# A change to a kernel

A Trainium2 kernel in raw Bass. Each change is traced through the code before it is run; then its result is given, and at the end why.

## The inputs

From the reference program:

~~~python
kernel_name = 'mk_vit_tower_d2_tok_img1024_r4_a0db8c'
~~~

The reference program's inputs, by name, type and shape:

~~~text
x: float32 [16, 3, 96, 96]
L0_tok_W_lin: float32 [256, 768]
L0_tok_b_lin: float32 [256]
L0_tok_class_token: float32 [1, 1, 256]
L0_tok_position_embeddings: float32 [1, 37, 256]
L0_attn_norm1_w: float32 [256]
L0_attn_norm2_w: float32 [256]
L0_attn_g_wq: float32 [256, 256]
L0_attn_g_kv_down: float32 [256, 64]
L0_attn_g_k_up: float32 [64, 64]
L0_attn_g_v_up: float32 [64, 64]
L0_attn_g_wo: float32 [256, 256]
L0_attn_l_wq: float32 [256, 256]
L0_attn_l_wk: float32 [256, 64]
L0_attn_l_wv: float32 [256, 64]
L0_attn_l_wo: float32 [256, 256]
L0_ffn_gate_w: float32 [32, 256]
L0_ffn_gate_bias: float32 [32]
L0_ffn_expert_gate: float32 [32, 128, 256]
L0_ffn_expert_up: float32 [32, 128, 256]
L0_ffn_expert_down: float32 [32, 256, 128]
L0_ffn_shared_gate: float32 [256, 256]
L0_ffn_shared_up: float32 [256, 256]
L0_ffn_shared_down: float32 [256, 256]
L1_attn_qkv_w: float32 [768, 256]
L1_attn_qkv_b: float32 [768]
L1_attn_out_w: float32 [256, 256]
L1_attn_out_b: float32 [256]
L1_ffn_w1: float32 [1024, 256]
L1_ffn_b1: float32 [1024]
L1_ffn_w2: float32 [256, 1024]
L1_ffn_b2: float32 [256]
~~~

## The kernel

This version passes the check below. Parts that the changes do not touch are left out, as marked.

~~~python
from contextlib import ExitStack
import concourse.bass as bass
from concourse import mybir
B = 16
PATCH, GRID = 16, 6
S = GRID * GRID + 1
T = B * S
D = 256
P = 128
C = D // P
KT = 3 * PATCH * PATCH // P
HEADS, KVH, HD = 16, 4, 16
LAT = 64
HALF = T // 2
HB = B // 2
PAIRS = B // 2
EP = 64
ROWS = 64 + S
TP = 640
# ... lines 20 to 23 left out
EXPERTS, TOPK, GROUPS, PER_GROUP = 32, 8, 4, 8
# ... lines 25 to 28 left out
TT = 5
FF = 1024
FC = FF // P
DVE_CHUNKS, ACT_CHUNKS, POOL_CHUNKS = (4, 5), 4, (6, 7)
ROUTED_SCALING = 2.5
LN_EPS, RMS_EPS = 1e-5, 1e-6
# ... lines 35 to 40 stand in the diff
WPIECES, VPIECES = 8, 8
WPIECE, VPIECE = C * FF // WPIECES, PAIRS * HEADS * 2 * (HD + 1) // VPIECES
# ... lines 43 to 46 left out
def _columns(table, widths):
    at = 0
# ... lines 49 to 60 left out
def program(nc, x, w_lin, consts, consts_bf, vecs, g_wq, g_down, g_k, g_v, g_wo, l_wq, l_wk, l_wv, l_wo,
# ... lines 62 to 64 left out
    with ExitStack() as ctx:
        def sb(name, shape, dt=f32):
            return ctx.enter_context(nc.sbuf_tensor(name, shape, dt))
        def sem(name):
            return ctx.enter_context(nc.semaphore(name))
# ... lines 70 to 76 left out
        wq_sb = [sb(f"wq_sb{a}", [P, C, D]) for a in range(2)]
# ... lines 78 to 80 left out
        lk_sb = sb("lk_sb", [P, C, P])
        lv_sb = sb("lv_sb", [P, C, KVH * HD])
        V4 = B * KVH * VP
        OT = C * T
# ... lines 85 to 88 left out
        w1_sb = sb("w1_sb", [P, C * FF])
        w2_sb = sb("w2_sb", [P, FC * D])
        w1q = sb("w1q", [P, C, FF], bf16)
        w2q = sb("w2q", [P, FC, D], bf16)
        posb = sb("posb", [P, C, S])
# ... lines 94 to 104 stand in the diff
        km = sb("km", [P, C, 4, TP])
        PAIRCOLS = C * 4 * 2 * S
# ... lines 107 to 110 left out
        v4 = region[:, OT:OT + V4].rearrange("p (i h g d) -> p i h g d", i=B, h=KVH, g=2)
# ... lines 112 to 117 left out
        sq2 = sb("sq2", [P, 2, HALF])
        rs = sb("rs", [P, 2, HALF])
        rs2 = sb("rs2", [P, 2, HALF])
# ... lines 121 to 149 left out
        wb = sb("wb", [P, NRING, T])
        pairs_r = split_all[:, 0:P]
# ... lines 152 to 157 stand in the diff
        pk = sb("pk", [P, 4])
        pk1 = sb("pk1", [1, 4])
        scale = sb("scale", [P, 4])
# ... lines 161 to 163 left out
        b2s = sb("b2s", [P, C])
        eps = sb("eps", [P, 4])
        spare = sb("spare", [P, 16])
        rc = sb("rc", [P, G4 * S])
        psum = ctx.enter_context(nc.psum_tensor("psum", [P, 8, 512], f32))
        ps = [psum[:, i, :] for i in range(8)]
        def const(name, rows=P):
            a, b = CONST_COLS[name]
            return cst[0:rows, a:b]
        def vector(name):
            a, b = VEC_COLS[name]
            return vec[:, a:b]
        ident_bf = cstb[:, 0:P]
        causal_bf = cstb[:, P:P + S]
        def half(hf):
            return slice(hf * HALF, (hf + 1) * HALF)
# ... lines 180 to 183 left out
        s_attn_w = [sem(f"attention_weights_loaded{a}") for a in range(2)]
        s_wo_w = sem("output_weights_loaded")
        s_ffw = sem("ffn_weights_loaded")
        s_moe_w = sem("router_and_last_attention_weights_loaded")
        s_ring = [sem(f"expert_loaded{i}") for i in range(NRING)]
        s_init = sem("buffers_initialised")
        s_vz = sem("zeros_and_ones_beside_the_values_ready")
        s_zero = sem("zeros_for_warming_up")
        s_tok = sem("embedding_summed")
        s_h = sem("stream_ready")
        s_mean = sem("mean_summed")
        s_cent = sem("tokens_centred")
        s_sq = sem("squares_ready")
        s_var = sem("variance_summed")
# ... lines 198 to 203 stand in the diff
        s_latv = sem("latent_copied")
        s_proj = sem("qk_projected")
        s_qcp = sem("qk_copied")
        s_swap = sem("qk_rows_exchanged")
# ... lines 208 to 211 left out
        s_qms = sem("qk_mean_square_summed")
        s_qars = sem("qk_table_rsqrt_ready")
# ... lines 214 to 217 left out
        s_vps = sem("values_projected")
        s_v = sem("values_copied")
# ... lines 220 to 278 left out
        NPROJ = 3 * 2
        def cent_count(n, hf):
            return 2 * {0: 0, 2: 1, 3: 2, 4: 3}[n] + hf + 1
# ... lines 282 to 294 left out
        def _(sp):
# ... lines 296 to 343 left out
            for hf in range(2):
                sp.wait_ge(s_fin, 2 * hf + 1)
                sp.dma_start(out[:, 0, half(hf)], x0[:, 0, half(hf)]).then_inc(s_out, 16)
            sp.wait_ge(s_out, 64)
        @block.gpsimd
        def _(pool):
# ... lines 350 to 370 stand in the diff
                    pool.wait_ge(s_rope, n + 1)
                    if n >= 2:
# ... lines 373 to 376 left out
                    pool.wait_ge(s_qars, n + 1)
# ... lines 378 to 380 left out
            def link(ins):
                own[0] += 1
                ins.then_inc(s_pool_own, 1)
                pool.wait_ge(s_pool_own, own[0])
            def layer_norm_stream(hf):
# ... lines 386 to 388 left out
                link(nc.gpsimd.tensor_tensor(t, t, y, ALU.mult))
                link(nc.gpsimd.tensor_scalar(t, t, -0.5, 1.5, ALU.mult, ALU.add))
                link(nc.gpsimd.tensor_tensor(t, t, y, ALU.mult))
# ... lines 392 to 403 stand in the diff
                nc.gpsimd.tensor_tensor(wl[i], ring[i], wh[i].bitcast(f32), ALU.subtract)\
                    .then_inc(s_wsl, 1)
# ... lines 406 to 413 left out
            def quantise_piece(k):
                w, wq_ = ((w1_sb, w1q), (w2_sb, w2q))[k // WPIECES]
                cols = slice(k % WPIECES * WPIECE, (k % WPIECES + 1) * WPIECE)
                nc.gpsimd.tensor_scalar(w[:, cols], w[:, cols], inv[:, k // WPIECES:k // WPIECES + 1], ROUND,
                                        ALU.mult, ALU.add).then_inc(s_wqt, 1)
                pool.wait_ge(s_wqt, k + 1)
                nc.gpsimd.tensor_scalar(wq_[:].rearrange("p c n -> p (c n)")[:, cols], w[:, cols], 1.0, -ROUND,
                                        ALU.mult, ALU.add).then_inc(s_wq, 1)
            def clear_piece(k):
                cols = slice(k * VPIECE, (k + 1) * VPIECE)
                nc.gpsimd.memset(region[:, cols], 0.0).then_inc(s_vz, 1)
            for u in range(NRING, UNITS):
# ... lines 426 to 434 left out
                elif k == 2 * WPIECES + VPIECES:
                    pool.wait_ge(s_vz, 1 + VPIECES)
                    pool.wait_ge(s_wsl, u + 1)
                    for b in range(2):
                        nc.gpsimd.memset(v16[64 * b:64 * b + S, :, :, b, HD:HD + 1], 1.0).then_inc(s_vz, 1)
                    pool.wait_ge(s_vz, VZ)
# ... lines 441 to 456 left out
        def _(act_e):
            own = [0]
            def link(ins):
                own[0] += 1
                ins.then_inc(s_act_own, 1)
                act_e.wait_ge(s_act_own, own[0])
# ... lines 463 to 467 left out
            for k in range(LEAD, KT):
                act_e.dma_start(w_lin_sb[:, k, :], w_lin[:, k, :]).then_inc(s_x[k], 16)
# ... lines 470 to 496 stand in the diff
                nc.scalar.activation(ars0[:, half(hf)], ps[2 + hf][:, 0:HALF], ACT.Abs_reciprocal_sqrt,
                                     bias=eps[:, 0:1]).then_inc(s_ars, 1)
# ... lines 499 to 501 left out
            def key_variants(a, hf):
                act_e.wait_ge(s_qk, a * NPROJ + QK_UNITS.index((2, hf)) + 1)
                if a == 1:
                    act_e.wait_ge(s_s, PAIRS)
                for g in range(ACT_VARIANTS):
                    ins = nc.scalar.activation(km[:, 0, g, half(hf)], sq[:, 0, half(hf)], ACT.Copy,
                                               scale=const("onehot4")[:, g:g + 1])
                ins.then_inc(s_km, 1)
            def qk_units(a):
                for u in range(NPROJ + 1):
                    n = a * NPROJ + u
                    if a == 0 and u < 2:
# ... lines 514 to 519 stand in the diff
                            act_e.wait_ge(s_swap, n - 1)
                        nc.scalar.activation(qcopy[:, u % 2, :], ps[4 + 2 * (u % 2)][:, 0:HALF], ACT.Copy)\
                            .then_inc(s_qcp, 1)
                        nc.scalar.activation(sq2[:, u % 2, :], ps[4 + 2 * (u % 2)][:, 0:HALF], ACT.Square)\
                            .then_inc(s_qsq, 1)
                    if u >= 1:
                        m = n - 1
# ... lines 527 to 539 stand in the diff
                for c in range(C):
                    dst = ot[:, c, 4 * g * S:4 * (g + 1) * S].rearrange("p (i s) -> p i s", i=4)
                    ins = nc.scalar.activation(dst, src[:, :, 64 * c:64 * c + S], ACT.Identity,
                                               bias=vector("qkv_b")[:, 4 + c:5 + c])
                ins.then_inc(s_ot, 1)
            def last_key_variants(p):
                if p >= 2:
                    act_e.wait_ge(s_sq_s, p - 1)
                for g in range(4):
# ... lines 549 to 556 stand in the diff
                                               ps[2 + j][rows, :].rearrange("p (i h d) -> p i h d", i=HB, h=KVH),
                                               ACT.Copy)
# ... lines 559 to 566 stand in the diff
                        n = a * PAIRS + p
                        act_e.wait_ge(s_s, n + 1)
                        if n >= 2:
                            act_e.wait_ge(s_o, n - 1)
                        sb0 = score_bank(a, p)
                        nc.scalar.activation(e[0:ROWS, p % 2, 0:EC].rearrange("p (k n) -> p k n", k=2),
                                             psum[0:ROWS, sb0:sb0 + 2, 0:HALFPOS * S], ACT.Exp,
                                             scale=HD ** -0.5 * (0.25 if a < 2 else 1.0)).then_inc(s_e, 1)
                    if a == 2 and p >= 4 and p % 2 == 0:
                        outputs_copied((p - 4) // 2)
# ... lines 577 to 590 stand in the diff
                    act_e.wait_ge(s_down, 2 * (u - NRING + 1))
# ... lines 592 to 595 left out
                high_part(i, i, 0, False)
# ... lines 597 to 603 stand in the diff
                .then_inc(s_sig, 1)
            load_table(ACT.Silu)
            def expert_unit(n, j, gate, bank=4):
                act_e.wait_ge(s_g, n + 1)
                nc.scalar.activation(gate, ps[bank][:, 0:HALF], ACT.Silu).then_inc(s_sg, 1)
                act_e.wait_ge(s_act, n + 1)
                nc.scalar.activation(ah[:, j, :], act[:, j, :], ACT.Copy).then_inc(s_ah, 1)
# ... lines 611 to 631 left out
            for hf in range(2):
                for m in range(C):
                    ins = nc.scalar.activation(h[:, m, half(hf)], ps[2 * m + hf][:, 0:HALF], ACT.Copy)
                ins.then_inc(s_h, 1)
            norm(3)
            load_table(ACT.Exp)
            for hf in range(2):
                for c in range(C):
                    act_e.wait_ge(s_qkps, 4 * hf + c + 1)
                    nc.scalar.activation(qt[:, c, half(hf)], ps[4 + 2 * c + hf][:, 0:HALF], ACT.Identity,
                                         bias=vector("qkv_b")[:, c:c + 1]).then_inc(s_qkev, 1)
            for b in range(4):
# ... lines 644 to 654 left out
                ins.then_inc(s_v, 1)
# ... lines 656 to 659 left out
            for ch in range(FC):
                act_e.wait_ge(s_f1, ch + 1)
                bank = 4 + 2 * (ch % 2)
                nc.scalar.activation(hid[:, ch, :].rearrange("p (h t) -> p h t", h=2), psum[:, bank:bank + 2, 0:HALF],
                                     ACT.Gelu, bias=b1s[:, ch:ch + 1], scale=sxw[:, 0:1]).then_inc(s_hid, 1)
# ... lines 665 to 668 left out
            for hf in range(2):
                act_e.wait_ge(s_fin, 2 * hf + 2)
                act_e.dma_start(out[:, 1, half(hf)], x0[:, 1, half(hf)]).then_inc(s_out, 16)
        @block.vector
        def _(dve):
            own = [0]
            def link(ins):
                own[0] += 1
                ins.then_inc(s_dve, 1)
                dve.wait_ge(s_dve, own[0])
            def bc(ap, dims):
                return ap.broadcast_to(dims)
            def centre(n):
                for hf in range(2):
                    dve.wait_ge(s_mean, cent_count(n, hf))
                    nc.vector.tensor_tensor(xc[:, :, half(hf)], h[:, :, half(hf)],
                                            bc(ps[hf][:, 0:HALF].unsqueeze(1), [P, C, HALF]), ALU.subtract)\
                        .then_inc(s_cent, 1)
            def norm_apply(n, count, eps_at=0, factor=1.0):
                for hf in range(2):
                    dve.wait_ge(s_ars, count + hf + 1)
                    t, y = nt[:, half(hf)], ars[:, half(hf)]
                    link(nc.vector.scalar_tensor_tensor(t, ps[2 + hf][:, 0:HALF], eps[:, eps_at:eps_at + 1], y,
# ... lines 692 to 700 stand in the diff
            def reduce_peaks(k, n, bank, count):
                dve.wait_ge(s_pkt, count)
                nc.vector.tensor_reduce(pk1[0:1, k:k + n], ps[bank][0:1, 0:n * P].rearrange("p (n c) -> p n c", n=n),
# ... lines 704 to 709 left out
            def qk_units(a):
                names = (("cos_g", "sin_g"), ("cos_l", "sin_l"))[a]
                cos, sin = (bc(const(x).unsqueeze(1), [P, HB, S]) for x in names)
                def images(ap):
# ... lines 714 to 719 stand in the diff
                        if n >= 2:
                            dve.wait_ge(s_rsum, n - 1)
                        nc.vector.tensor_tensor(images(rb[:, u % 2, :]), images(ps[b0 + 1][:, 0:HALF]), sin,
                                                ALU.mult)
                        dve.wait_ge(s_qsq, n + 1)
                        nc.vector.tensor_tensor(images(ra[:, u % 2, :]), images(ps[b0][:, 0:HALF]), cos,
                                                ALU.mult).then_inc(s_rope, 1)
                    if u >= 1:
# ... lines 728 to 734 stand in the diff
                        ins = nc.vector.scalar_tensor_tensor(dst, t, -3.0, rt[:, k, :], ALU.add, ALU.mult)
                        ins.then_inc(s_qk, 1)
                    if u >= 2 and QK_UNITS[u - 2][0] == 2:
                        hf = QK_UNITS[u - 2][1]
                        for g in range(ACT_VARIANTS, 4):
# ... lines 740 to 745 stand in the diff
                bank = ps[p % 2]
# ... lines 747 to 749 left out
                nc.vector.tensor_tensor(ot4[:, :, 2 * p * S:2 * (p + 1) * S].rearrange("p c (b s) -> p b c s", b=2),
                                        bank[:, 0:G4 * S].rearrange("p (b c s) -> p b c s", b=2, c=C),
                                        rc[:].rearrange("p (b c s) -> p b c s", b=2, c=C), ALU.mult).then_inc(s_on, 1)
            def normalise_outputs(p):
# ... lines 754 to 762 left out
                nc.vector.tensor_tensor(on[:, p % 2, :, :].rearrange("p b (h d) -> p h b d", h=HALFPOS),
# ... lines 764 to 769 stand in the diff
                                         ALU.add))
            for hf in range(2):
                dve.wait_ge(s_tok, hf + 1)
                for c in range(C):
                    ins = nc.vector.tensor_tensor(
                        h[:, c, half(hf)].rearrange("p (b s) -> p b s", s=S),
                        ps[2 * c + hf][:, 0:HALF].rearrange("p (b s) -> p b s", s=S),
                        bc(posb[:, c, :].unsqueeze(1), [P, HB, S]), ALU.add)
                ins.then_inc(s_h, 1)
# ... lines 779 to 792 stand in the diff
                        dve.wait_ge(s_x0s, hf + 1)
                    for m in range(C):
                        ins = nc.vector.tensor_tensor((x0, tmp)[a][:, m, half(hf)], x0[:, m, half(hf)],
                                                      ps[4 + 2 * m + hf][:, 0:HALF], ALU.add)
                    if a == 0:
                        ins.then_inc(s_x0, 1)
                    else:
# ... lines 800 to 810 stand in the diff
                                        ALU.subtract).then_inc(s_xs, 1)
            scales_of(0, 2, 7, 1).then_inc(s_sc, 1)
            def shared_product(n, j):
                dve.wait_ge(s_sg, n + 1)
                dve.wait_ge(s_u, n + 1)
                nc.vector.tensor_tensor(act[:, j, :], sg[:, j, :], ps[5 + 2 * j][:, 0:HALF], ALU.mult).then_inc(s_act, 1)
            dve.wait_ge(s_sig, 1)
            bias = bc(vector("gate_bias").unsqueeze(1), [P, TT, EXPERTS])
# ... lines 819 to 860 left out
            def expert_unit(n, j, gate, weight):
                dve.wait_ge(s_sg, n + 1)
                nc.vector.tensor_tensor(gu[:, j, :], gate, weight, ALU.mult).then_inc(s_mulc, 1)
                dve.wait_ge(s_u, n + 1)
                dve.wait_ge(s_mulc, n + (1 - 2 * SHARED))
                nc.vector.tensor_tensor(act[:, j, :], gu[:, j, :], ps[5][:, 0:HALF], ALU.mult).then_inc(s_act, 1)
# ... lines 867 to 878 left out
            for u in range(UNITS - UNITS % NRING, UNITS):
                dve.wait_ge(s_wb[u % NRING], u // NRING * 16)
# ... lines 881 to 887 stand in the diff
                    nc.vector.tensor_scalar(kt[:, c, half(hf)], ps[2 * c + hf][:, 0:HALF],
                                            vector("qkv_b")[:, 2 + c:3 + c], None, ALU.add).then_inc(s_kev, 1)
            nc.vector.tensor_copy(pairs_r, const("pairs")).then_inc(s_kmr, 1)
# ... lines 891 to 910 left out
            for hf in range(2):
                dve.wait_ge(s_wo, 4 + hf + 1)
                for m in range(C):
                    ins = nc.vector.scalar_tensor_tensor(h[:, m, half(hf)], ps[4 + 2 * m + hf][:, 0:HALF],
                                                         vector("out_b")[:, m:m + 1], h[:, m, half(hf)],
# ... lines 916 to 923 stand in the diff
            scales_of(2, 1, 7, 2).then_inc(s_sc, 1)
            dve.wait_ge(s_sc, 2)
            link(nc.vector.tensor_scalar(xn[:, :, 0:T], xn[:, :, 0:T], inv[:, 2:3], ROUND, ALU.mult, ALU.add))
            nc.vector.tensor_scalar(xq[:], xn[:, :, 0:T], -ROUND, None, ALU.add).then_inc(s_xq, 1)
            nc.vector.tensor_tensor(sxw[:, 0:1], scale[:, 0:1], scale[:, 2:3], ALU.mult).then_inc(s_sc, 1)
            dve.wait_ge(s_sc, 3)
            nc.vector.tensor_scalar(b1s[:], vector("b1"), sxw[:, 0:1], None, ALU.mult).then_inc(s_sc, 1)
# ... lines 931 to 938 left out
            nc.vector.tensor_tensor(sxw[:, 1:2], scale[:, 1:2], scale[:, 3:4], ALU.mult).then_inc(s_sc, 1)
# ... lines 940 to 943 left out
            for ch in (*DVE_CHUNKS, *range(ACT_CHUNKS)):
                if ch < ACT_CHUNKS:
                    dve.wait_ge(s_hs, ch + 1)
                nc.vector.tensor_scalar(hidq[:, ch, :], hid[:, ch, :], -ROUND, None, ALU.add).then_inc(s_hq, 1)
# ... lines 948 to 954 stand in the diff
                for m in range(C):
                    ins = nc.vector.scalar_tensor_tensor(x0[:, m, half(hf)], ps[2 * m + hf][:, 0:HALF], sxw[:, 1:2],
                                                         x0[:, m, half(hf)], ALU.mult, ALU.add)
                    ins.then_inc(s_fin, 1)
        @block.tensor
        def _(pe):
            def mm(out_, lhsT, rhs, start, stop):
                return nc.tensor.matmul(out_, lhsT, rhs, start=start, stop=stop, skip_group_check=True)
# ... lines 963 to 988 stand in the diff
                for c in range(C):
                    ins = mm(ps[2 + hf][0:LAT, 0:HALF], down_sb[:, c, :], xn[:, c, half(hf)], c == 0, c == C - 1)
                ins.then_inc(s_lat, 1)
            def qk_units(a):
                for u in range(NPROJ + 1):
                    n = a * NPROJ + u
                    if u < NPROJ:
# ... lines 996 to 1002 stand in the diff
                            pe.wait_ge(s_rope, n - 1)
                        bank = ps[4 + 2 * (u % 2)][:, 0:HALF]
                        if j == 2 and a == 0:
                            ins = mm(bank, gk_sb[:], latent[:, half(hf)], True, True)
# ... lines 1007 to 1024 stand in the diff
                if p >= 1:
                    pe.wait_ge(s_mx, p)
                for c in range(C):
                    cols = slice(c * 4 * S, (c + 1) * 4 * S)
                    for r in range(2):
                        rows = slice(64 * r, 64 * r + 64)
                        for b in range(2):
                            at = (2 * p + b) * S
# ... lines 1033 to 1035 left out
            def scores(a, p):
                n = a * PAIRS + p
                b0 = score_bank(a, p)
                if a < 2:
                    if p >= 2:
                        pe.wait_ge(s_e, n - 1)
                    for gp in range(2):
                        rows = slice(64 * gp, 64 * gp + 64)
# ... lines 1044 to 1102 left out
            def transposes(p):
# ... lines 1104 to 1107 left out
                for b in range(2):
                    at = ((p % 2) * 2 + b) * P
# ... lines 1110 to 1119 left out
            def project_out():
                for hf in range(2):
                    pe.wait_ge(s_ot, 2 * (hf + 1))
                    for m in range(C):
                        for c in range(C):
                            ins = mm(ps[4 + 2 * m + hf][:, 0:HALF], outw_sb[:, c, m * P:(m + 1) * P],
# ... lines 1126 to 1131 stand in the diff
                        for g in range(2):
                            out_ = ps[2 + j][64 * g:64 * g + 64, i * KVH * HD:(i + 1) * KVH * HD]
# ... lines 1134 to 1140 stand in the diff
                pe.wait_ge(s_km, 2 * a + hf + 1)
                pe.wait_ge(s_kmv, 2 * a + hf + 1)
            def attention(a):
                lead = 1 if a == 2 else 0
                for p in range(PAIRS + 2 + lead):
                    if a == 2 and p < PAIRS:
                        row_scores(p)
                    if a == 2 and p == lead:
                        pe.wait_ge(s_v, 8)
                    if a < 2 and p == PAIRS // 2:
                        half_ready(a, 1)
                    if 0 <= p - lead < PAIRS:
                        scores(a, p - lead)
                    if 0 <= p - lead - 1 < PAIRS:
                        if a < 2 and p == 1:
                            if a == 0:
                                keep_busy(3, ATTENTION_BUSY)
                            value_sums(a, 1)
                            pe.wait_ge(s_v, 2 * a + 1)
                            pe.wait_ge(s_qk, NPROJ * (a + 1))
                        if a < 2 and p == 1 + PAIRS // 2:
                            pe.wait_ge(s_v, 2 * a + 2)
                        if a < 2:
                            grouped_values(a, p - 1)
                        else:
                            weighted_values(p - 2)
                    if a == 2 and 0 <= p - lead - 2:
                        transposes(p - 3)
            def peak_rows(k, n, bank, count):
                pe.wait_ge(s_pk, count)
                for q in range(n):
                    ins = mm(ps[bank][0:1, q * P:(q + 1) * P], pk[:, k + q:k + q + 1], const("ident"), True, True)
                ins.then_inc(s_pkt, 1)
            def peak_broadcast(k, n, bank, count):
                pe.wait_ge(s_pk1, count)
                mm(ps[bank][:, 0:n], const("ones", 1), pk1[0:1, k:k + n], True, True).then_inc(s_pkb, 1)
            pe.wait_ge(s_zero, 1)
            keep_busy(7, START_BUSY, zeros[:, 0:P], zeros[:, 0:HALF])
            for k in range(KT):
                pe.wait_ge(s_x[k], 32)
                for hf in range(2):
                    for c in range(C):
                        ins = mm(ps[2 * c + hf][:, 0:HALF], w_lin_sb[:, k, c * P:(c + 1) * P],
# ... lines 1184 to 1197 stand in the diff
                half_ready(a, 0)
                attention(a)
# ... lines 1200 to 1203 left out
            def seed(m):
                for hf in range(2):
                    mm(ps[2 * m + hf][:, 0:HALF], const("ident"), h[:, m, half(hf)], True, False)
# ... lines 1207 to 1216 stand in the diff
            ins.then_inc(s_log, 1)
            def three(out_, parts_w, parts_x, start, stop):
# ... lines 1219 to 1222 left out
            def up_sums(u, i, hf, bank=4, waits=None):
# ... lines 1224 to 1287 left out
                down_sums(u, i, 1)
            pe.wait_ge(s_down, 2 * UNITS)
# ... lines 1290 to 1296 stand in the diff
                        for k in range(C):
                            ins = mm(bank, qkv_sb[:, k, part * D + c * P:part * D + (c + 1) * P],
                                     xn[:, k, half(hf)], k == 0, k == C - 1)
                        ins.then_inc(s_qkps, 1)
            for b in range(4):
                pe.wait_ge(s_qkev, (1, 3, 2, 4)[b])
                for q in range(2):
                    for k in range(C):
                        for j in range(2):
                            at = (4 * b + 2 * q + j) * S
                            ins = mm(ps[4 + b][64 * j:64 * j + 64, q * D:(q + 1) * D],
                                     xn[:, k, at:at + 64], qkv_sb[:, k, 2 * D:3 * D], k == 0, k == C - 1)
                ins.then_inc(s_vps, 1)
            pe.wait_ge(s_kev, 4)
            pe.wait_ge(s_kmr, 1)
            pe.wait_ge(s_v, 6)
            pe.wait_ge(s_vz, VZ)
# ... lines 1314 to 1447 left out
~~~

## The check

Each version is built for the chip and then run in the instruction-level simulator with its race detector on. The run must end, and the outputs must be finite and agree with the reference within bounds. A version can fail by a data race, a semaphore race, a deadlock, NaN or inf, wrong values, a read of memory that it has not written, or a refusal by the build. The simulator fills memory that was never written with NaN and refuses most reads of bytes that still belong to an earlier tile.

## Change 1, to the kernel above

~~~diff
--- before.py
+++ after.py
@@ -35,6 +35,7 @@
 START_BUSY = 16
 BUSY = ((7, (0, 4, 14)), (0, (5, 0, 10)), (3, (5, 0, 8)), (7, (6, 4, 14)), (3, (5, 4, 10)))
 LEAD = 3
+STREAM_BUSY = 2
 ATTENTION_BUSY = 5
 QK_UNITS = ((0, 0), (1, 0), (2, 0), (2, 1), (0, 1), (1, 1))
 ACT_VARIANTS = 2
@@ -94,11 +95,14 @@
         h = sb("h", [P, C, T])
         xc = sb("xc", [P, C, T])
         sq = sb("sq", [P, C, T])
-        x0 = sb("x0", [P, C, T])
+        x0 = sb("x0", [P, C, TP])
         xn = sb("xn", [P, C, TP])
         ars = sb("ars", [P, T])
         ars0 = sb("ars0", [P, T])
-        var = sb("var", [P, T])
+        var = sb("var", [P, TP])
+        et = var
+        rv = sb("rv", [P, B])
+        rw = sb("rw", [P, B])
         nt = sb("nt", [P, T])
         latent = sb("latent", [LAT, TP])
         qt = sb("qt", [P, C, TP])
@@ -152,6 +156,8 @@
         sg, gu, act = ra, rb, rt
         ah = sb("ah", [P, 2, HALF], f32r)
         al = sb("al", [P, 2, HALF], f32r)
+        er = ah[0:64].rearrange("p h t -> p (h t)")
+        both_parts = al[0:64, 0, 0:P]
         hidq = km[:].rearrange("p c i t -> p (c i t)").bitcast(bf16)[:, 0:FC * T].rearrange("p (c t) -> p c t", c=FC)
         xq = sq[:].rearrange("p c t -> p (c t)").bitcast(bf16)[:, 0:C * T].rearrange("p (c t) -> p c t", c=C)
         peak = sb("peak", [P, FC])
@@ -198,6 +204,12 @@
         s_ars = sem("table_rsqrt_ready")
         s_xw = sem("tokens_weighted")
         s_xn = sem("normalised_ready")
+        s_fold = sem("second_norm_weight_in_the_weights")
+        s_et = sem("epsilon_over_square_scale_ready")
+        s_er = sem("epsilon_parts_ready")
+        s_sel = sem("part_adder_ready")
+        s_rv = sem("value_scales_summed")
+        s_rvt = sem("value_scales_table_rsqrt")
         s_x0s = sem("attention_stream_normalised")
         s_x0 = sem("attention_stream_ready")
         s_lat = sem("latent_summed")
@@ -350,21 +362,26 @@
             nc.gpsimd.memset(eps[:, 0:1], LN_EPS).then_inc(s_init, 1)
             nc.gpsimd.memset(eps[:, 1:2], RMS_EPS * LN_EPS / (1.0 + RMS_EPS)).then_inc(s_init, 1)
             nc.gpsimd.memset(eps[:, 2:3], RMS_EPS).then_inc(s_init, 1)
+            nc.gpsimd.memset(eps[:, 3:4], RMS_EPS * RMS_EPS).then_inc(s_init, 1)
+            nc.gpsimd.memset(et[:, T:TP], 1.0).then_inc(s_init, 1)
+            nc.gpsimd.memset(x0[:, :, T:TP], 0.0).then_inc(s_init, 1)
             nc.gpsimd.memset(xn[:, :, T:TP], 0.0).then_inc(s_init, 1)
             nc.gpsimd.memset(latent[:, T:TP], 0.0).then_inc(s_init, 1)
             nc.gpsimd.memset(qt[:, :, T:TP], 0.0).then_inc(s_init, 1)
             nc.gpsimd.memset(e[:, :, EC:], 1.0).then_inc(s_init, 1)
-            def norm_weighted(n, weight):
-                src = x0 if n == 1 else xc
+            def norm_weighted(weight):
                 for hf in range(2):
-                    if n == 1:
-                        pool.wait_ge(s_x0, hf + 1)
-                    else:
-                        pool.wait_ge(s_cent, cent_count(n, hf))
+                    pool.wait_ge(s_cent, cent_count(0, hf))
                     for c in range(C):
-                        ins = nc.gpsimd.tensor_scalar(xn[:, c, half(hf)], src[:, c, half(hf)],
+                        ins = nc.gpsimd.tensor_scalar(xn[:, c, half(hf)], xc[:, c, half(hf)],
                                                       weight[:, c:c + 1], 0.0, ALU.mult, ALU.add)
                     ins.then_inc(s_xw, 1)
+            def weight_folded(weight):
+                pool.wait_ge(s_attn_w[1], 48)
+                for w in (wq_sb[1], lk_sb, lv_sb):
+                    for c in range(C):
+                        ins = nc.gpsimd.tensor_scalar(w[:, c, :], w[:, c, :], weight[:, c:c + 1], 0.0, ALU.mult, ALU.add)
+                    ins.then_inc(s_fold, 1)
             def rope_sums(a):
                 for u in range(NPROJ):
                     n = a * NPROJ + u
@@ -392,12 +409,12 @@
                 nc.gpsimd.tensor_tensor(x0[:, :, half(hf)], xc[:, :, half(hf)],
                                         t.unsqueeze(1).broadcast_to([P, C, HALF]), ALU.mult).then_inc(s_x0s, 1)
             pool.wait_ge(s_tok, 2)
-            norm_weighted(0, vector("norm1"))
+            norm_weighted(vector("norm1"))
             nc.gpsimd.memset(region[:, OT:OT + V4], 0.0).then_inc(s_vz, 1)
+            weight_folded(vector("norm2"))
             rope_sums(0)
             for hf in range(2):
                 layer_norm_stream(hf)
-            norm_weighted(1, vector("norm2"))
             rope_sums(1)
             def low_part(u, i):
                 pool.wait_ge(s_wsh, u + 1)
@@ -470,27 +487,33 @@
             act_e.dma_start(down_sb[:], g_down).then_inc(s_attn_w[0], 16)
             act_e.dma_start(gk_sb[:], g_k).then_inc(s_attn_w[0], 16)
             act_e.dma_start(gv_sb[:], g_v).then_inc(s_attn_w[0], 16)
-            act_e.wait_ge(s_init, 8)
+            act_e.wait_ge(s_init, 11)
             act_e.wait_ge(s_cst, 48)
             warmed = [0]
             def load_table(func):
                 k = warmed[0]
                 warmed[0] += 1
                 nc.scalar.activation(spare[:, k:k + 1], eps[:, 0:1], func)
-            def norm(n, mean=True, eps_at=0):
+            def squares(n, hf, src):
+                nc.scalar.activation(sq[:, :, half(hf)], src[:, :, half(hf)], ACT.Square).then_inc(s_sq, 1)
+            def norm(n, eps_at=0):
                 load_table(ACT.Abs_reciprocal_sqrt)
                 for hf in range(2):
-                    if mean:
-                        act_e.wait_ge(s_cent, cent_count(n, hf))
-                        src = xc
-                    else:
-                        act_e.wait_ge(s_x0, hf + 1)
-                        src = x0
-                    nc.scalar.activation(sq[:, :, half(hf)], src[:, :, half(hf)], ACT.Square).then_inc(s_sq, 1)
+                    act_e.wait_ge(s_cent, cent_count(n, hf))
+                    squares(n, hf, xc)
                 for hf in range(2):
                     act_e.wait_ge(s_var, 2 * n + hf + 1)
                     nc.scalar.activation(ars[:, half(hf)], ps[2 + hf][:, 0:HALF], ACT.Abs_reciprocal_sqrt,
                                          bias=eps[:, eps_at:eps_at + 1]).then_inc(s_ars, 1)
+            def stream_squares(hf):
+                act_e.wait_ge(s_x0, hf + 1)
+                squares(1, hf, x0)
+            def epsilon_scaled(hf):
+                act_e.wait_ge(s_var, 2 + hf + 1)
+                nc.scalar.activation(et[:, half(hf)], ps[2 + hf][:, 0:HALF], ACT.Identity,
+                                     bias=eps[:, 3:4], scale=RMS_EPS)
+                nc.scalar.activation(er[:, half(hf)], ps[2 + hf][0:64, 0:HALF], ACT.Identity,
+                                     bias=eps[0:64, 3:4], scale=RMS_EPS).then_inc(s_et, 1)
             def layer_norm_scale(hf):
                 act_e.wait_ge(s_xn, hf + 1)
                 nc.scalar.activation(var[:, half(hf)], ps[2 + hf][:, 0:HALF], ACT.Identity, bias=eps[:, 0:1])
@@ -514,6 +537,11 @@
                         layer_norm_scale(u)
                     if a == 0 and 1 <= u < 3:
                         latent_copied(u - 1)
+                    if a == 1 and u == 1:
+                        epsilon_scaled(0)
+                        stream_squares(1)
+                    if a == 1 and u == 3:
+                        epsilon_scaled(1)
                     if u < NPROJ:
                         act_e.wait_ge(s_proj, n + 1)
                         if n >= 2:
@@ -527,13 +555,21 @@
                         act_e.wait_ge(s_qms, m + 1)
                         if m >= 2:
                             act_e.wait_ge(s_qk, m - 1)
-                        nc.scalar.activation(rs[:, (u - 1) % 2, :], ps[(u - 1) % 2][:, 0:HALF],
-                                             ACT.Abs_reciprocal_sqrt, bias=eps[:, 2:3]).then_inc(s_qars, 1)
+                        if a == 0:
+                            nc.scalar.activation(rs[:, (u - 1) % 2, :], ps[(u - 1) % 2][:, 0:HALF],
+                                                 ACT.Abs_reciprocal_sqrt, bias=eps[:, 2:3]).then_inc(s_qars, 1)
+                        else:
+                            nc.scalar.activation(rs[:, (u - 1) % 2, :], ps[(u - 1) % 2][:, 0:HALF],
+                                                 ACT.Abs_reciprocal_sqrt).then_inc(s_qars, 1)
                         act_e.wait_ge(s_qars, m + 1)
                         nc.scalar.activation(rs2[:, (u - 1) % 2, :], rs[:, (u - 1) % 2, :], ACT.Square)\
                             .then_inc(s_qars2, 1)
                     if u >= 2 and QK_UNITS[u - 2][0] == 2:
                         key_variants(a, QK_UNITS[u - 2][1])
+                    if a == 1 and u == NPROJ - 1:
+                        act_e.wait_ge(s_rv, 1)
+                        nc.scalar.activation(rv[:], ps[3][:, 0:B], ACT.Abs_reciprocal_sqrt, scale=1.0 / RMS_EPS)\
+                            .then_inc(s_rvt, 1)
             def outputs_copied(g):
                 act_e.wait_ge(s_ott, 2 * g + 2)
                 src = ps[2 + g % 2][:].rearrange("p (i w) -> p i w", i=4)
@@ -549,8 +585,8 @@
                     ins = nc.scalar.activation(kvar[:, p % 2, 1, g, :], kt[:, 1, 2 * p * S:2 * (p + 1) * S], ACT.Copy,
                                                scale=const("onehot4")[:, g:g + 1])
                 ins.then_inc(s_kvar1, 1)
-            def values_copied(a, j):
-                act_e.wait_ge(s_vps, 2 * a + j + 1)
+            def values_copied(j):
+                act_e.wait_ge(s_vps, j + 1)
                 for g in range(2):
                     rows = slice(64 * g, 64 * g + S)
                     ins = nc.scalar.activation(v4[rows, HB * j:HB * (j + 1), :, g, :],
@@ -559,8 +595,8 @@
                 ins.then_inc(s_v, 1)
             def attention(a):
                 for p in range(PAIRS + 2):
-                    if a < 2 and p == 2:
-                        values_copied(a, 1)
+                    if a == 0 and p == 2:
+                        values_copied(1)
                     if a == 2 and p + 2 < PAIRS:
                         last_key_variants(p + 2)
                     if p < PAIRS:
@@ -577,14 +613,16 @@
                 if a == 2:
                     outputs_copied(PAIRS // 2 - 1)
             norm(0, eps_at=1)
-            for a in range(2):
-                if a == 1:
-                    norm(1, mean=False, eps_at=2)
-                qk_units(a)
-                load_table(ACT.Exp)
-                act_e.wait_ge(s_vz, 1)
-                values_copied(a, 0)
-                attention(a)
+            qk_units(0)
+            load_table(ACT.Exp)
+            act_e.wait_ge(s_vz, 1)
+            values_copied(0)
+            attention(0)
+            load_table(ACT.Abs_reciprocal_sqrt)
+            stream_squares(0)
+            qk_units(1)
+            load_table(ACT.Exp)
+            attention(1)
             def high_part(u, i, r, reused=True):
                 act_e.wait_ge(s_ring[i], r * 16 + 16)
                 if reused:
@@ -597,7 +635,7 @@
             norm(2)
             load_table(ACT.Sigmoid)
             for hf in range(2):
-                act_e.wait_ge(s_xn, 4 + hf + 1)
+                act_e.wait_ge(s_xn, 2 + hf + 1)
                 nc.scalar.activation(xh[:, :, half(hf)], xn[:, :, half(hf)], ACT.Copy).then_inc(s_xh, 1)
             act_e.wait_ge(s_log, 1)
             nc.scalar.activation(sig[:].rearrange("p t n -> p (t n)"), ps[6][:, 0:TT * EXPERTS], ACT.Sigmoid)\
@@ -692,9 +730,9 @@
                                                         ALU.add, ALU.mult))
                     link(nc.vector.scalar_tensor_tensor(t, t, -0.5 * factor, y, ALU.mult, ALU.mult))
                     link(nc.vector.scalar_tensor_tensor(t, t, 1.5 * factor, y, ALU.add, ALU.mult))
-                    if n < 2:
-                        dve.wait_ge(s_xw, 2 * n + hf + 1)
-                    nc.vector.tensor_tensor(xn[:, :, half(hf)], (xn if n < 2 else xc)[:, :, half(hf)],
+                    if n == 0:
+                        dve.wait_ge(s_xw, hf + 1)
+                    nc.vector.tensor_tensor(xn[:, :, half(hf)], (xn if n == 0 else xc)[:, :, half(hf)],
                                             bc(t.unsqueeze(1), [P, C, HALF]), ALU.mult).then_inc(s_xn, 1)
             def weight_peak(k, w):
                 nc.vector.tensor_reduce(pk[:, k:k + 1], w[:], AX.X, ALU.max, apply_absolute_value=True).then_inc(s_pk, 1)
@@ -714,6 +752,8 @@
                     return ap.rearrange("p (b s) -> p b s", s=S)
                 for u in range(NPROJ + 1):
                     n = a * NPROJ + u
+                    if a == 1 and u in (1, 3):
+                        epsilon_parts(u // 2)
                     if u < NPROJ:
                         dve.wait_ge(s_swap, n + 1)
                         b0 = 4 + 2 * (u % 2)
@@ -728,7 +768,10 @@
                         w, k = u - 1, (u - 1) % 2
                         dve.wait_ge(s_qars2, n)
                         t = ps[k][:, 0:HALF]
-                        link(nc.vector.scalar_tensor_tensor(t, t, eps[:, 2:3], rs2[:, k, :], ALU.add, ALU.mult))
+                        if a == 0:
+                            link(nc.vector.scalar_tensor_tensor(t, t, eps[:, 2:3], rs2[:, k, :], ALU.add, ALU.mult))
+                        else:
+                            link(nc.vector.tensor_tensor(t, t, rs2[:, k, :], ALU.mult))
                         dve.wait_ge(s_rscaled, n)
                         j, hf = QK_UNITS[w]
                         dst = qt[:, j, half(hf)] if j < 2 else sq[:, 0, half(hf)]
@@ -740,6 +783,24 @@
                             ins = nc.vector.tensor_scalar(km[:, 0, g, half(hf)], sq[:, 0, half(hf)],
                                                           const("onehot4")[:, g:g + 1], None, ALU.mult)
                         ins.then_inc(s_kmv, 1)
+            def epsilon_parts(hf):
+                dve.wait_ge(s_et, hf + 1)
+                nc.vector.tensor_tensor(er[32:64, half(hf)], et[32:64, half(hf)], er[32:64, half(hf)].bitcast(f32),
+                                        ALU.subtract).then_inc(s_er, 1)
+            def values_scaled(j):
+                if j == 0:
+                    dve.wait_ge(s_rvt, 1)
+                    link(nc.vector.scalar_tensor_tensor(rw[:], ps[3][:, 0:B], 1.0 / RMS_EPS, rv[:], ALU.mult, ALU.mult))
+                    link(nc.vector.scalar_tensor_tensor(rw[:], rw[:], -0.5, rv[:], ALU.mult, ALU.mult))
+                    link(nc.vector.scalar_tensor_tensor(rw[:], rw[:], 1.5, rv[:], ALU.add, ALU.mult))
+                dve.wait_ge(s_vps, 2 + j + 1)
+                for g in range(2):
+                    rows = slice(64 * g, 64 * g + S)
+                    ins = nc.vector.tensor_tensor(
+                        v4[rows, HB * j:HB * (j + 1), :, g, :],
+                        ps[2 + j][rows, :].rearrange("p (i h d) -> p i h d", i=HB, h=KVH),
+                        bc(rw[rows, HB * j:HB * (j + 1)].unsqueeze(2).unsqueeze(3), [S, HB, KVH, HD]), ALU.mult)
+                ins.then_inc(s_v, 1)
             def normalise_grouped(a, p):
                 n = a * PAIRS + p
                 dve.wait_ge(s_o, n + 1)
@@ -764,6 +825,9 @@
                                         o[:, :, :, 0:HD],
                                         bc(den.unsqueeze(3), [P, HALFPOS, 2, HD]), ALU.mult).then_inc(s_on, 1)
             nc.vector.memset(zeros[:], 0.0).then_inc(s_zero, 1)
+            nc.vector.memset(et[0:64, 0:P], 1.0 / 32).then_inc(s_sel, 1)
+            dve.wait_ge(s_sel, 1)
+            nc.vector.tensor_copy(both_parts, et[0:64, 0:P]).then_inc(s_sel, 1)
             dve.wait_ge(s_cst, 48)
             nc.vector.tensor_copy(cstb[:], nt[:, 0:NBF]).then_inc(s_init, 1)
             link(nc.vector.tensor_tensor(posb[:].rearrange("p c s -> p (c s)"), vector("pos"), vector("base"),
@@ -779,14 +843,15 @@
             centre(0)
             norm_apply(0, 0, 1, (1.0 + RMS_EPS) ** -0.5)
             for a in range(2):
+                qk_units(a)
                 if a == 1:
-                    norm_apply(1, 4, 2)
-                qk_units(a)
+                    values_scaled(0)
                 for p in range(PAIRS):
                     normalise_grouped(a, p)
-                if a == 0:
-                    dve.wait_ge(s_ffw, 32)
-                    weight_peak(0, w1_sb)
+                    if a == 1 and p == 1:
+                        values_scaled(1)
+                dve.wait_ge(s_ffw, 32)
+                weight_peak(a, (w1_sb, w2_sb)[a])
                 for hf in range(2):
                     dve.wait_ge(s_wo, 2 * a + hf + 1)
                     if a == 0:
@@ -800,11 +865,9 @@
                         link(ins)
                         nc.vector.tensor_tensor(h[:, :, half(hf)], h[:, :, half(hf)], tmp[:, :, half(hf)], ALU.add)\
                             .then_inc(s_h, 1)
-                if a == 0:
-                    weight_peak(1, w2_sb)
             centre(2)
             reduce_peaks(0, 2, 6, 1)
-            norm_apply(2, 6)
+            norm_apply(2, 4)
             for hf in range(2):
                 dve.wait_ge(s_xh, hf + 1)
                 nc.vector.tensor_tensor(xl[:, :, half(hf)], xn[:, :, half(hf)], xh[:, :, half(hf)].bitcast(f32),
@@ -881,7 +944,7 @@
                 for j in range(2):
                     expert_unit(2 * u + j, j, ps[6 + j][:, 0:HALF], wb[:, u % NRING, half(j)])
             centre(3)
-            norm_apply(3, 8)
+            norm_apply(3, 6)
             for hf in range(2):
                 for c in range(C):
                     dve.wait_ge(s_qkps, 4 * hf + 2 + c + 1)
@@ -916,8 +979,8 @@
                                                          ALU.add, ALU.add)
                 ins.then_inc(s_h, 1)
             centre(4)
-            norm_apply(4, 10)
-            dve.wait_ge(s_xn, 10)
+            norm_apply(4, 8)
+            dve.wait_ge(s_xn, 8)
             nc.vector.tensor_reduce(pk[:, 2:3], xn[:, :, 0:T], AX.XY, ALU.max, apply_absolute_value=True)\
                 .then_inc(s_pk, 1)
             reduce_peaks(2, 1, 7, 2)
@@ -948,7 +1011,7 @@
             dve.wait_ge(s_sc, 6)
             link(nc.vector.tensor_scalar(b2s[:], vector("b2"), sxw[:, 1:2], None, ALU.mult))
             for m in range(C):
-                ins = nc.vector.tensor_scalar(x0[:, m, :], h[:, m, :], b2s[:, m:m + 1], None, ALU.add)
+                ins = nc.vector.tensor_scalar(x0[:, m, 0:T], h[:, m, :], b2s[:, m:m + 1], None, ALU.add)
             link(ins)
             for hf in range(2):
                 dve.wait_ge(s_f2, hf + 1)
@@ -963,26 +1026,26 @@
             def keep_busy(bank, count, lhsT=ident_bf, rhs=cstb[:, 0:1].broadcast_to([P, HALF])):
                 for _ in range(count):
                     mm(ps[bank][:, 0:HALF], lhsT, rhs, True, True)
-            def norm(n, mean=True):
+            def mean_square(n, hf):
+                pe.wait_ge(s_sq, 2 * n + hf + 1)
+                for c in range(C):
+                    ins = mm(ps[2 + hf][:, 0:HALF], const("mean"), sq[:, c, half(hf)], c == 0, c == C - 1)
+                ins.then_inc(s_var, 1)
+            def norm(n):
                 spare_bank, busy = BUSY[n]
                 if n:
                     keep_busy(spare_bank, busy[0])
-                if mean:
-                    for hf in range(2):
-                        pe.wait_ge(s_h, cent_count(n, hf))
-                        for c in range(C):
-                            ins = mm(ps[hf][:, 0:HALF], const("mean"), h[:, c, half(hf)], c == 0, c == C - 1)
-                        ins.then_inc(s_mean, 1)
-                    if n == 2:
-                        peak_rows(0, 2, 6, 2)
-                    spare_bank = 7
-                    keep_busy(spare_bank, busy[1])
                 for hf in range(2):
-                    pe.wait_ge(s_sq, 2 * n + hf + 1)
+                    pe.wait_ge(s_h, cent_count(n, hf))
                     for c in range(C):
-                        ins = mm(ps[2 + hf][:, 0:HALF], const("mean"), sq[:, c, half(hf)], c == 0, c == C - 1)
-                    ins.then_inc(s_var, 1)
-                keep_busy(spare_bank, busy[2])
+                        ins = mm(ps[hf][:, 0:HALF], const("mean"), h[:, c, half(hf)], c == 0, c == C - 1)
+                    ins.then_inc(s_mean, 1)
+                if n == 2:
+                    peak_rows(0, 2, 6, 2)
+                keep_busy(7, busy[1])
+                for hf in range(2):
+                    mean_square(n, hf)
+                keep_busy(7, busy[2])
             def latent_sums(hf):
                 pe.wait_ge(s_xn, hf + 1)
                 pe.wait_ge(s_ars, 2 + hf + 1)
@@ -996,7 +1059,10 @@
                         j, hf = QK_UNITS[u]
                         if a == 0 and 1 <= u < 3:
                             latent_sums(u - 1)
-                        pe.wait_ge(s_xn, 2 * a + hf + 1)
+                        if a == 0:
+                            pe.wait_ge(s_xn, hf + 1)
+                        else:
+                            pe.wait_ge(s_x0, hf + 1)
                         if a == 0 and j == 2:
                             pe.wait_ge(s_latv, hf + 1)
                         if u >= 2:
@@ -1007,18 +1073,33 @@
                         else:
                             for c in range(C):
                                 w = wq_sb[a][:, c, j * P:(j + 1) * P] if j < 2 else lk_sb[:, c, :]
-                                ins = mm(bank, w, xn[:, c, half(hf)], c == 0, c == C - 1)
+                                ins = mm(bank, w, (xn, x0)[a][:, c, half(hf)], c == 0, c == C - 1)
                         ins.then_inc(s_proj, 1)
+                        if a == 1 and u in (0, 2):
+                            mean_square(1, u // 2)
                     if u >= 1:
                         pe.wait_ge(s_qsq, n)
                         if u >= 3:
                             pe.wait_ge(s_qk, n - 2)
-                        mm(ps[(u - 1) % 2][:, 0:HALF], const("headmean"), sq2[:, (u - 1) % 2, :], True, True)\
-                            .then_inc(s_qms, 1)
+                        ins = mm(ps[(u - 1) % 2][:, 0:HALF], const("headmean"), sq2[:, (u - 1) % 2, :], True, a == 0)
+                        if a == 1:
+                            hf = QK_UNITS[u - 1][1]
+                            pe.wait_ge(s_er, hf + 1)
+                            ins = mm(ps[(u - 1) % 2][:, 0:HALF], both_parts, er[:, half(hf)], False, True)
+                        ins.then_inc(s_qms, 1)
                     if u < NPROJ:
                         pe.wait_ge(s_qcp, n + 1)
                         mm(ps[4 + 2 * (u % 2) + 1][:, 0:HALF], const("swap"), qcopy[:, u % 2, :], True, True)\
                             .then_inc(s_swap, 1)
+                    if a == 1 and u == 4:
+                        value_scales()
+            def value_scales():
+                pe.wait_ge(s_et, 2)
+                for i in range(B):
+                    for g in range(2):
+                        ins = mm(ps[3][64 * g:64 * g + 64, i:i + 1], et[0:1, i * S:i * S + 64], const("ones", 1)[:, 0:1],
+                                 True, True)
+                ins.then_inc(s_rv, 1)
             def row_scores(p):
                 pe.wait_ge(s_kvar, p + 1)
                 pe.wait_ge(s_kvar1, p + 1)
@@ -1126,6 +1207,8 @@
                                      ot[:, c, half(hf)], c == 0, c == C - 1)
                     ins.then_inc(s_wo, 1)
             def value_sums(a, j):
+                if a == 1 and j == 1:
+                    pe.wait_ge(s_v, 3)
                 for i in range(HB):
                     at = (HB * j + i) * S
                     for c in range(a + 1):
@@ -1134,7 +1217,7 @@
                             if a == 0:
                                 ins = mm(out_, latent[:, at:at + 64], gv_sb[:], True, True)
                             else:
-                                ins = mm(out_, xn[:, c, at:at + 64], lv_sb[:, c, :], c == 0, c == C - 1)
+                                ins = mm(out_, x0[:, c, at:at + 64], lv_sb[:, c, :], c == 0, c == C - 1)
                 ins.then_inc(s_vps, 1)
             def half_ready(a, hf):
                 pe.wait_ge(s_qk, a * NPROJ + (NPROJ // 2, NPROJ)[hf])
@@ -1184,14 +1267,15 @@
                                  patches[:, k, half(hf)], k == 0, k == KT - 1)
                     if k == KT - 1:
                         ins.then_inc(s_tok, 1)
-            pe.wait_ge(s_init, 8)
+            pe.wait_ge(s_init, 11)
             pe.wait_ge(s_cst, 48)
             norm(0)
             pe.wait_ge(s_attn_w[0], 64)
             for a in range(2):
                 if a == 1:
-                    norm(1, mean=False)
-                    pe.wait_ge(s_attn_w[1], 48)
+                    keep_busy(0, STREAM_BUSY)
+                    pe.wait_ge(s_fold, 3)
+                    pe.wait_ge(s_sel, 2)
                 qk_units(a)
                 value_sums(a, 0)
                 pe.wait_ge(s_rope, NPROJ * (a + 1))
@@ -1207,10 +1291,10 @@
             pe.wait_ge(s_cent, cent_count(2, 1))
             seed(0)
             pe.wait_ge(s_moe_w, 48)
-            pe.wait_ge(s_xn, 5)
+            pe.wait_ge(s_xn, 3)
             for t in range(TT):
                 if t == HALF // P:
-                    pe.wait_ge(s_xn, 6)
+                    pe.wait_ge(s_xn, 4)
                 for c in range(C):
                     ins = mm(ps[6][:, t * EXPERTS:(t + 1) * EXPERTS], xn[:, c, t * P:(t + 1) * P],
                              gate_sb[:, c, :], c == 0, c == C - 1)
@@ -1290,7 +1374,7 @@
             mm(ps[7][0:1, 0:1], const("ones")[:, 0:1], const("ones")[:, 0:1], True, True).then_inc(s_acc, 1)
             norm(3)
             for hf in range(2):
-                pe.wait_ge(s_xn, 6 + hf + 1)
+                pe.wait_ge(s_xn, 4 + hf + 1)
                 for part in range(2):
                     for c in range(C):
                         bank = ps[4 * (1 - part) + 2 * c + hf][:, 0:HALF]
~~~

### Trace

1. The hunks in order.
- `STREAM_BUSY = 2`.
- `x0` and `var` widen to TP=640; `et` aliases `var`; `rv` and `rw` are new.
- `er` is a view of `ah[0:64]`, `both_parts` a view of `al`.
- Six semaphores are added.
- Pool: three extra init memsets, norm2 scaling of `xn` replaced by `weight_folded`.
- ACT: `stream_squares`, `epsilon_scaled`, a table rsqrt without bias for a=1, `rv`, and value copies only for a=0.
- DVE: `epsilon_parts`, `values_scaled`, no `norm_apply(1)`, `weight_peak(1)` moved ahead of `s_wo`.
- PE: `mean_square`, an accumulating `er` matmul, `value_scales` in bank 3, a=1 operands from `x0`.
- `s_xn`, `s_ars` and `s_init` thresholds are renumbered.

2. Init count. Pool now increments for eps 0..3 (4), et, x0, xn, latent, qt, e (6), giving 10, and DVE `cstb` adds 1: 11. ACT and PE wait for 11. Exact.

3. Counters with norm 1 gone. `s_xn` after norms 0, 2, 3, 4 is 2, 4, 6, 8. Waits: ACT `2 + hf + 1`, PE 3 and 4, PE `4 + hf + 1`, DVE 8. `s_ars`: norm 0 gives 2, `ars0` gives 4, norm 2 gives 6; `norm_apply(2, 4)`, `(3, 6)`, `(4, 8)` match. `s_var` and `s_sq` still get two each from stage 1, so `2 * n` stays right for n=2. `s_pk` keeps its total of two before `peak_rows`. No count is off.

4. Is the algebra kept? Formerly q = W(w·x)/sqrt(ms+eps), then divided by sqrt(mean q²+eps). Multiplying through by ms+eps, the unscaled q' needs mean q'² + eps·(ms+eps). `epsilon_scaled` gives `RMS_EPS`·ms + eps², with bias `eps[:, 3:4]`. Both match. For values, et/eps = ms+eps, the argument given through `scale=1.0 / RMS_EPS`. `rw` runs s·rv, then -0.5·s·rv², then (that+1.5)·rv, one Newton step.

5. Does the `er` matmul add et once? Rows 0..31 hold rounded et, rows 32..63 hold et minus rounded et, all weighted 1/32: 32·(1/32)·(hi+lo)=et. Both f32r operands are written under that type: `both_parts` by `tensor_copy`, `er` by ACT and DVE. The headmean matmul has start True, the second False, with no other matmul into that bank between. The Trainium skill's PSUM page says the second adds where the bits are set; both write all 128 partitions and 296 columns. `epsilon_parts` reads two SBUF inputs both starting at partition 32, so no quadrant mismatch.

6. First trips of `qk_units(1)`, n=6 upward.
- PE u=0 waits `s_x0` 1, projects, then `mean_square(1, 0)` waits `s_sq` 3, from ACT `stream_squares(0)`, issued before ACT's loop.
- ACT u=0 copies; DVE u=0 ropes.
- ACT u=1: `epsilon_scaled(0)` waits `s_var` 3, done. `stream_squares(1)` waits `s_x0` 2, incremented by DVE before its loop.
- DVE u=1: `s_et` 1, then `s_er` 1.
- PE u=1 projects before asking `s_er` 1, so ACT's `s_proj` 8 is met.

7. Middle and last trips. PE u=2: `mean_square(1, 1)` waits `s_sq` 4, met. PE u=3 uses unit (2,0) and needs `s_er` 1 only. ACT u=3 needs `s_var` 4, met; DVE u=3 then gives `s_er` 2. PE u=4 handles unit (2,1), needs `s_er` 2: DVE issues that before its own u=3 swap wait. `value_scales` at the end of u=4 needs `s_et` 2; ACT u=5 needs `s_rv` 1. No cycle appears.

8. Bank 3 hazards. Writer 1, `mean_square(1, 1)`; reader ACT `epsilon_scaled(1)`, ending in `s_et` 2. Writer 2, `value_scales`, waits `s_et` 2. Readers: ACT after `s_rv`, DVE after `s_rvt`. Writer 3, `value_sums(1, 1)`, waits `s_v` 3. ACT gave 2 in a=0, and DVE gives the third after its `ps[3]` read, closed by a link. Bank 2 goes `mean_square(1, 0)`, ACT read, then `value_sums(1, 0)`, behind `s_et`.

9. Could scores of a=1 enter banks 2 or 3 before DVE's `values_scaled(1)`, which runs later than ACT's old copy? The body of `score_bank` is left out. The `s_e, n - 1` wait for p>=2 fits two slots of two banks, and outputs use `ps[p % 2]`, which leaves 4..7; the printed lines show no conflict.

10. Value order. DVE `values_scaled(0)` waits `s_vps` 3, given by PE straight after `qk_units(1)`. PE p=1 then runs `value_sums(1, 1)` giving 4, and `grouped_values(1, 0)`. DVE after p=1 waits 4 and gives `s_v` 4; PE asks that at p=5. Overwriting `v4` from a=0 follows DVE's `s_o` waits for all eight pairs. Later `s_v` waits 6 and 8 still count 4 from here plus 4.

11. Unwritten reads? `value_scales` at i=15 reads et columns 555..618; T=592, and 592..639 hold 1.0. `value_sums(1, 1)` reads `x0` to column 618, zeros from the memset. i=7 reads to 322, inside half 1, covered by `s_x0` 2. `ps[3][:, 0:16]` gets both 64-row groups.

12. The `var` alias. DVE's early 1/32 fill precedes ACT's layer-norm write, which waits on `s_xn` from later DVE work after links. Pool reads `var` before `s_x0s`; DVE waits on that before `s_x0`, and ACT's et write comes through `s_var`. Closed.

13. `sq` reuse. Keys of a=1 go into `sq[:, 0, half(0)]` at DVE u=3, after `mean_square(1, 0)` at PE u=0, via `s_qars2`. Half 1 at u=4 comes after PE u=2. Old readers of a=0 finished before `s_x0`.

14. Folding. Pool waits `s_attn_w[1]` 48, the full count PE used before; PE waits `s_fold` 3 before any a=1 projection. The SP load lines are left out; nothing printed ties them to late work. `ah` and `al` are next written in the expert phase, behind these reads.

15. Space grows by 384+192+128=704 bytes per partition; the total cannot be formed. The table-load count is unchanged, so `spare` holds.

16. Forecast: no fault was found. The riskiest access is the reuse of bank 3 by value scales and then value sums, closed by `pe.wait_ge(s_v, 3)`. Residual doubt lies in hidden bank choices and SBUF space. A pass is expected.

Verdict before the run: it passes the check (chance of passing: 82 in 100).

### Result

The version failed with a data race.

~~~text
PsumBankConflict: PSUM bank conflict (core 0): PE WRITE(psum) and the earlier DVE READ(psum) both use PSUM bank 5, partitions 0-31, and nothing orders them: the earlier instruction is DVE instruction #67 and engine PE is only synchronized with DVE instructions through #66.
Prior Instruction I-1182 : DVE TensorTensor wait:S[attention_stream_normalised]>=2 out=[dt.float32@x0_set+296:[[1280, 128], [1, 296]]] in=[dt.float32@x0_set+296:[[1280, 128], [1, 296]], dt.float32@psum_set+2560:[[4096, 128], [1, 296]]] op=AluOpType.add 
Current Instruction I-2285 :  PE Matmult wait:S[qk_copied]>=7 out=[dt.float32@psum_set+2560:[[4096, 128], [1, 296]]] in=[dt.float32@qcopy_set:[[592, 128], [1, 296]], dt.float32@cst_set+384:[[1005, 128], [1, 128]]] start_tensor_calc=True stop_tensor_calc=True tile_size=(128, 128) tile_position=(0, 0)  update:S[qk_rows_exchanged]++1
~~~

## Trying a fix

PE instruction I-2285 writes bank 5 after `s_qcp` 7, so it is the swap matmul of `qk_units(1)` at u=0, n=6. DVE instruction I-1182 reads bank 5 for the `x0` add of hf=1, m=0, since `4 + 2 * m + hf` is 5. Unit (0, 0) asks only `pe.wait_ge(s_x0, hf + 1)`, count 1, which covers the reads of banks 4 and 6; ACT's copy at u=0 learns no more. The old `s_xn` wait followed both adds; its replacement by `s_x0`, with `norm(1, mean=False)` removed as well, set this off. The repair must order the first swap after `s_x0` 2. Bank 7 at u=1 then follows in program order. Waiting just before the swap, not before the projection, keeps projection and squares of half 0 ahead.

~~~diff
--- before.py
+++ after.py
@@ -1089,4 +1089,6 @@
                         ins.then_inc(s_qms, 1)
                     if u < NPROJ:
+                        if a == 1 and u == 0:
+                            pe.wait_ge(s_x0, 2)
                         pe.wait_ge(s_qcp, n + 1)
                         mm(ps[4 + 2 * (u % 2) + 1][:, 0:HALF], const("swap"), qcopy[:, u % 2, :], True, True)\
~~~

DVE gives `s_x0` 2 after its bank 5 and bank 7 reads, so every swap of stage 1 follows them. Both output projections were issued before this wait and DVE needs nothing from the new loop, so no cycle arises. No count or space changes. The remaining risk is a second fault that this early stop hid, in value scaling, the mixed accumulation into banks 0 and 1, or numeric bounds; the printed orderings there appear closed. Chance of passing: 84 in 100.

The patched version passed the check.

The run confirms that the race is gone and that no second fault stops the check; the patched version was not run on a chip. The patch cures the fault with one wait at one trip. It gives up the overlap of the first swap with the half-1 add, and keeps the early projection and squares. Raising the projection's own `s_x0` wait to 2 at u=0 would also cure it, but would hold those back.

## Why change 1 failed

The deciding rule comes from the message: a PE write and a DVE read of one bank and the same partitions need an order.

Before the change, the `s_xn` wait and the second mean-square matmul of `norm(1, mean=False)` gave that order.

A chip could be harmed (not run). The PSUM page says the collision raises an error and colliding reads return wrong data. Without overlap, a swap that lands first replaces the output sums that the add still needs.

The trace in hindsight. Step 8 checked reuse of banks 2 and 3 only, and no step visited banks 4 to 7 at the first trip of `qk_units(1)`. Step 6 wrote "PE u=0 waits `s_x0` 1, projects" and left out the swap. It tested that schedule for deadlock, not for the readers of the banks it writes.

The printed add with `ps[4 + 2 * m + hf]`, set beside the swap's `ps[4 + 2 * (u % 2) + 1]`, would have shown the shared bank.

The trace never listed the waits lost with `norm(1, mean=False)`. Its second mean-square matmul waited for `s_sq` 4, which ACT gave only after `s_x0` 2.

Bank 7, written by the swap at u=1, was safe even in the failing version: PE first waits for `s_er` 1, which DVE gives after both adds. Step 16 placed its doubt in hidden bank choices, but this fault was in printed lines. It also called the reuse of bank 3 the riskiest access, while bank 5 was the one left unordered.

To carry over. When a norm stage is removed so that the next stage starts on half of the stream, list every PSUM bank that its first trips write, scratch banks included, and check that the weaker wait covers the previous stage's reads of each.
